# Reworked batch-0 prologue (half-tile x loads, look-ahead in the h phase, earlier weight loads) and float32r hi/lo split of the A0·A1 cross product

A Trainium2 kernel in raw Bass, reviewed for correctness before it was run.

## The reference

~~~python
import numpy as np
import jax
import jax.numpy as jnp
def _softmax(x, axis=-1):
    return jax.nn.softmax(x, axis=axis)
def _gelu(x):
    return jax.nn.gelu(x, approximate=True)
def _silu(x):
    return jax.nn.silu(x)
def _sigmoid(x):
    return jax.nn.sigmoid(x)
def _layernorm(x, axis=-1, eps=1e-05):
    m = jnp.mean(x, axis=axis, keepdims=True)
    v = jnp.var(x, axis=axis, keepdims=True)
    return (x - m) / jnp.sqrt(v + eps)
def _scatter_add(tgt, idx, src, axis=0):
    return tgt.at[idx].add(src)
def _segment_sum(src, seg, n):
    return jax.ops.segment_sum(src, seg, n)
kernel_name = 'mk_cond_resid_d2_seqx_r2_b44e0b'
def setup_inputs(seed: int=0):
    np.random.seed(seed)
    _w = jnp.asarray
    def _rec_inputs():
        import jax
        import jax.numpy as jnp
        _rk = jax.random.key(seed)
        x = -0.000125 + 0.9999 * jax.random.normal(jax.random.fold_in(_rk, 1), (8, 512, 2048), jnp.float32)
        _lenS = 512 - jax.random.randint(jax.random.fold_in(_rk, 7), (8,), 0, max(1, 512 // 4) + 1, jnp.int32)
        _lenS2 = 512 - jax.random.randint(jax.random.fold_in(_rk, 8), (8,), 0, max(1, 512 // 4) + 1, jnp.int32)
        itok_B_3_7 = jax.random.randint(jax.random.fold_in(_rk, 11), (8,), 3, 8, jnp.int32)
        itok_B_0_15 = jax.random.randint(jax.random.fold_in(_rk, 12), (8,), 0, 16, jnp.int32)
        return (x, itok_B_3_7, itok_B_0_15)
    x, itok_B_3_7, itok_B_0_15 = _rec_inputs()
    def _L0_cond_setup():
        import jax, jax.numpy as jnp
        import numpy as np
        RANK = 16
        ALPHA = 16.0
        SCALING = ALPHA / RANK
        N_ADAPTERS = 8
        IN_F = 2048
        OUT_F = 2048
        BATCH = 4
        SEQ = 1024
        key = jax.random.key(seed)
        kx, ka, kb, ki = jax.random.split(key, 4)
        x = jax.random.normal(kx, (BATCH, SEQ, IN_F), dtype=jnp.float32)
        A = jax.random.normal(ka, (N_ADAPTERS, OUT_F, RANK), dtype=jnp.float32) * 0.02
        B = jax.random.normal(kb, (N_ADAPTERS, RANK, IN_F), dtype=jnp.float32) * 0.02
        adapter_ids = jax.random.randint(ki, (BATCH,), 0, N_ADAPTERS, dtype=jnp.int32)
        return {'x': x, 'A': A, 'B': B, 'adapter_ids': adapter_ids}
    _L0_cond_all = _L0_cond_setup()
    _L0_cond_in = {k: v for k, v in _L0_cond_all.items() if k in ('A', 'B')}
    del _L0_cond_all
    def _L1_cond_setup():
        import jax, jax.numpy as jnp
        import numpy as np
        SCALING = 16.0 / 16
        key = jax.random.key(seed)
        k1, k2, k3, k4, k5 = jax.random.split(key, 5)
        B, S, D_IN, D_OUT, R, N_ADPT = (8, 1024, 2048, 2048, 16, 16)
        x = jax.random.normal(k1, (B, S, D_IN), dtype=jnp.float32)
        adapter_indices = jax.random.randint(k2, (B,), 0, N_ADPT, dtype=jnp.int32)
        W = jax.random.normal(k3, (D_IN, D_OUT), dtype=jnp.float32) * 0.02
        lora_A = jax.random.normal(k4, (N_ADPT, D_IN, R), dtype=jnp.float32) * 0.02
        lora_B = jax.random.normal(k5, (N_ADPT, R, D_OUT), dtype=jnp.float32) * 0.02
        return {'x': x, 'adapter_indices': adapter_indices, 'W': W, 'lora_A': lora_A, 'lora_B': lora_B}
    _L1_cond_all = _L1_cond_setup()
    _L1_cond_in = {k: v for k, v in _L1_cond_all.items() if k in ('W', 'lora_A', 'lora_B')}
    del _L1_cond_all
    return {'x': x, 'itok_B_3_7': itok_B_3_7, 'itok_B_0_15': itok_B_0_15, 'L0_cond_A': _L0_cond_in['A'], 'L0_cond_B': _L0_cond_in['B'], 'L1_cond_W': _L1_cond_in['W'], 'L1_cond_lora_A': _L1_cond_in['lora_A'], 'L1_cond_lora_B': _L1_cond_in['lora_B']}
def reference(x, itok_B_3_7, itok_B_0_15, L0_cond_A, L0_cond_B, L1_cond_W, L1_cond_lora_A, L1_cond_lora_B):
    import jax
    import jax.numpy as jnp
    def _L0_cond_ref(x, A, B, adapter_ids):
        import jax, jax.numpy as jnp
        import numpy as np
        RANK = 16
        ALPHA = 16.0
        SCALING = ALPHA / RANK
        N_ADAPTERS = 8
        IN_F = 2048
        OUT_F = 2048
        BATCH = 4
        SEQ = 1024
        B_sel = B[adapter_ids]
        A_sel = A[adapter_ids]
        Bx = jnp.einsum('bni,bri->bnr', x, B_sel)
        out = jnp.einsum('bnr,bor->bno', Bx, A_sel)
        return out * SCALING
    def _L1_cond_ref(x, adapter_indices, W, lora_A, lora_B):
        import jax, jax.numpy as jnp
        import numpy as np
        SCALING = 16.0 / 16
        base_out = jnp.einsum('bsi,io->bso', x, W)
        A = lora_A[adapter_indices]
        Bm = lora_B[adapter_indices]
        xr = jnp.einsum('bsi,bir->bsr', x, A)
        lora_out = jnp.einsum('bsr,bro->bso', xr, Bm)
        return base_out + lora_out * SCALING
    x = x + _L0_cond_ref(x, L0_cond_A, L0_cond_B, itok_B_3_7)
    x = x + _L1_cond_ref(x, itok_B_0_15, L1_cond_W, L1_cond_lora_A, L1_cond_lora_B)
    return x
_drawn_inputs = setup_inputs
def setup_inputs(seed=0):
    import zlib
    import numpy as np
    out = dict(_drawn_inputs(seed))
    spreads = {}
    factors = {}
    for name, (base, spread) in spreads.items():
        noise = np.random.default_rng([zlib.crc32(name.encode()), seed]).standard_normal(out[name].shape)
        drawn = base * np.exp(spread * noise) if base else spread * noise
        out[name] = jnp.asarray(drawn.astype(out[name].dtype))
    for name, factor in factors.items():
        out[name] = (out[name] * factor).astype(out[name].dtype)
    return out
~~~

## The kernel before

This version passed the check below.

~~~python
from contextlib import ExitStack
import concourse.bass as bass
from concourse import mybir
F32 = mybir.dt.float32
F32R = mybir.dt.float32r
I32 = mybir.dt.int32
ALU = mybir.AluOpType
P = 128
def lora_residual_program(nc, xT, ids0, ids1, A0, A0n, B0, W, A1, B1, yT):
    NB = ids0.shape[1]
    NA0, R, D = A0.shape
    NA1 = B1.shape[0]
    C = D // P
    N = xT.shape[3]
    HALF = C // 2
    REP = P // R
    BANDS = 4
    BAND = P // BANDS
    LEAD = 9
    with ExitStack() as ctx:
        def sb(name, shape, dt=F32):
            return ctx.enter_context(nc.sbuf_tensor(name, shape, dt))
        def pb(name, shape):
            return ctx.enter_context(nc.psum_tensor(name, shape, F32))
        def sem(name):
            return ctx.enter_context(nc.semaphore(name))
        h_hi = [sb(f"h_hi{i}", [P, C, N], F32R) for i in range(2)]
        h_lo = [sb(f"h_lo{i}", [P, C, N], F32R) for i in range(2)]
        w_raw = [sb(f"w_raw{i}", [P, C + 1, P]) for i in range(2)]
        w_hi = [sb(f"w_hi{i}", [P, C + 1, P], F32R) for i in range(2)]
        w_lo = [sb(f"w_lo{i}", [P, C, P], F32R) for i in range(2)]
        xh = [sb(f"xh{i}", [P, 2, N]) for i in range(2)]
        b_raw = sb("b_raw", [P, C, R])
        a1_raw = sb("a1_raw", [P, C, R])
        a0_raw = sb("a0_raw", [P, C, R])
        lr_stk = [sb(f"lr_stk{i}", [P, 2, 2, 2, 2, R], F32R) for i in range(2)]
        a0_rep = [sb(f"a0_rep{i}", [P, 2, REP, R]) for i in range(2)]
        g_stk = sb("g_stk", [P, 2, 2, 2, R], F32R)
        a_raw = [sb(f"a_raw{i}", [P, 2 * P]) for i in range(2)]
        a_stk = [sb(f"a_stk{i}", [P, 2 * P], F32R) for i in range(2)]
        bx_stk = sb("bx_stk", [P, N], F32R)
        xr_stk = sb("xr_stk", [P, N], F32R)
        y_out = [sb(f"y_out{i}", [P, N]) for i in range(2)]
        ids = sb("ids", [1, 2, NB], I32)
        y_ps = [pb(f"y_ps{i}", [P, N]) for i in range(2)]
        hd_ps = pb("hd_ps", [P, 2, N])
        lr_ps = pb("lr_ps", [P, N])
        g_ps = pb("g_ps", [P, R])
        ids_loaded = sem("ids_loaded")
        w_loaded = [sem(f"w_loaded{i}") for i in range(2)]
        x_loaded = [sem(f"x_loaded{i}") for i in range(2)]
        a_loaded = [sem(f"a_loaded{i}") for i in range(2)]
        b_loaded = sem("b_loaded")
        a1_loaded = sem("a1_loaded")
        a0_loaded = sem("a0_loaded")
        y_stored = [sem(f"y_stored{i}") for i in range(2)]
        w_hi_done = sem("w_hi_done")
        w_lo_done = sem("w_lo_done")
        main_done = sem("main_done")
        y_hi_added = sem("y_hi_added")
        y_done = sem("y_done")
        a0_rep_done = sem("a0_rep_done")
        lr_hi_done = sem("lr_hi_done")
        x_hi_done = sem("x_hi_done")
        prep_mm_done = sem("prep_mm_done")
        a_hi_done = sem("a_hi_done")
        a_lo_done = sem("a_lo_done")
        x_joined = sem("x_joined")
        hd_done = sem("hd_done")
        h_added = sem("h_added")
        h_hi_done = sem("h_hi_done")
        lo_done = sem("lo_done")
        g_hi_done = sem("g_hi_done")
        g_lo_done = sem("g_lo_done")
        bx_hi_done = sem("bx_hi_done")
        bx_lo_done = sem("bx_lo_done")
        bx_done = sem("bx_done")
        xr_done = sem("xr_done")
        xr_hi_done = sem("xr_hi_done")
        xr_lo_done = sem("xr_lo_done")
        xr_stacked = sem("xr_stacked")
        lr_zeroed = sem("lr_zeroed")
        g_zeroed = sem("g_zeroed")
        block = ctx.enter_context(nc.Block())
        def two(chunk):
            return bass.ds(chunk, 2)
        @block.sync
        def _(sp):
            sp.dma_start(ids[:, 0, :], ids0).then_inc(ids_loaded, 16)
            sp.dma_start(ids[:, 1, :], ids1).then_inc(ids_loaded, 16)
            sp.wait_ge(ids_loaded, 32)
            def id0(b):
                return sp.value_load(ids[0:1, 0, bass.ds(b, 1)], min_val=0, max_val=NA0 - 1)
            def id1(b):
                return sp.value_load(ids[0:1, 1, bass.ds(b, 1)], min_val=0, max_val=NA1 - 1)
            def rows_rep(dst, src):
                return dst, src.unsqueeze(0).broadcast_to([REP, R, src.shape[-1]])
            def load_w(b, j, u, a1, first=False):
                if not first:
                    sp.wait_ge(w_lo_done, b * C + j - 1)
                sp.dma_start(w_raw[u][:, 0:C, :], W[bass.ds(j, 1), :, :, :].rearrange("a p c n -> (a p) c n")
                             ).then_inc(w_loaded[u], 16)
                dst, src = rows_rep(w_raw[u][:, C, :], B1[bass.ds(a1, 1), :, bass.ds(j * P, P)]
                                    .rearrange("a r n -> (a r) n"))
                sp.dma_start(dst, src).then_inc(w_loaded[u], 16)
            def load_x(bp, j, u, first=False):
                if not first:
                    sp.wait_ge(lo_done, bp * C + j - 1)
                sp.dma_start(xh[u][:, :, :], xT[bass.ds(bp * HALF + j, 1), :, :, :]
                             .rearrange("a p c n -> (a p) c n")).then_inc(x_loaded[u], 16)
            def load_a(bp, k, u, a0, first=False):
                if not first:
                    sp.wait_ge(a_lo_done, bp * HALF + k - 1)
                dst, src = rows_rep(a_raw[u][:, :], A0[bass.ds(a0, 1), :, bass.ds(k * 2 * P, 2 * P)]
                                    .rearrange("a r n -> (a r) n"))
                sp.dma_start(dst, src).then_inc(a_loaded[u], 16)
            def load_low_rank(bp, a0, a1, first=False):
                if not first:
                    sp.wait_ge(prep_mm_done, bp * HALF)
                for dst, src, a, loaded in ((b_raw, B0, a0, b_loaded), (a1_raw, A1, a1, a1_loaded),
                                            (a0_raw, A0n, a0, a0_loaded)):
                    sp.dma_start(dst[:, :, :], src[bass.ds(a, 1), :, :, :].rearrange("a p c r -> (a p) c r")
                                 ).then_inc(loaded, 16)
            def store_y(s, u):
                sp.wait_ge(y_done, s + 1)
                sp.dma_start(yT[bass.ds(s, 1), :, :].rearrange("a p n -> (a p) n"), y_out[u][:, :]
                             ).then_inc(y_stored[u], 16)
            for u in range(2):
                sp.sem_inc(y_stored[u], 1)
            a0, a1 = id0(0), id1(0)
            load_low_rank(0, a0, a1, first=True)
            for u in range(2):
                load_x(0, u, u, first=True)
            with sp.Fori(1, HALF // 2) as jj:
                for u in range(2):
                    load_x(0, 2 * jj + u, u)
            for u in range(2):
                load_w(0, u, u, a1, first=True)
            for u in range(2):
                load_a(0, u, u, a0, first=True)
            with sp.Fori(1, HALF // 2) as kk:
                for u in range(2):
                    load_a(0, 2 * kk + u, u, a0)
            def batch(b, prep=True, first=False):
                a1_now = id1(b)
                if prep:
                    a0, a1 = id0(b + 1), id1(b + 1)
                    load_low_rank(b + 1, a0, a1)
                def slot(jj, u, kind):
                    j = 2 * jj + u
                    if not (first and isinstance(j, int) and j < 2):
                        load_w(b, j, u, a1_now)
                    if kind == "x":
                        load_x(b + 1, j, u)
                    elif kind == "h":
                        load_a(b + 1, j - HALF, u, a0)
                    if not (first and isinstance(j, int) and j < 3):
                        store_y(b * C + j - 3, 1 - u)
                ahead = 2 if first else 0
                for jj in range(ahead):
                    for u in range(2):
                        slot(jj, u, "x")
                if prep:
                    with sp.Fori(ahead, HALF // 2) as jj:
                        for u in range(2):
                            slot(jj, u, "x")
                    with sp.Fori(HALF // 2, HALF) as jj:
                        for u in range(2):
                            slot(jj, u, "h")
                else:
                    with sp.Fori(0, HALF) as jj:
                        for u in range(2):
                            slot(jj, u, None)
            batch(0, first=True)
            with sp.Fori(1, NB - 1) as b:
                batch(b)
            batch(NB - 1, prep=False)
            for s in range(NB * C - 3, NB * C):
                store_y(s, s % 2)
            for u in range(2):
                sp.wait_ge(y_stored[u], 16 * (NB * C // 2) + 1)
        @block.scalar
        def _(act):
            def split_w(s, u, first=False):
                act.wait_ge(w_loaded[u], (s - u) * 16 + 32)
                if not first:
                    act.wait_ge(main_done, s)
                act.copy(w_hi[u][:, :, :], w_raw[u][:, :, :]).then_inc(w_hi_done, 1)
            def x_step(bp, par, j, u, first=False):
                if not first:
                    act.wait_ge(prep_mm_done, bp * HALF + j - 1)
                for which, (raw, loaded) in enumerate(((b_raw, b_loaded), (a1_raw, a1_loaded))):
                    act.wait_ge(loaded, bp * 16 + 16)
                    last = act.copy(lr_stk[u][:, :, which, :, 0, :],
                                    raw[:, two(2 * j), :].unsqueeze(2).broadcast_to([P, 2, 2, R]))
                last.then_inc(lr_hi_done, 1)
                act.wait_ge(a0_loaded, bp * 16 + 16)
                act.copy(a0_rep[u][:, :, :, :],
                         a0_raw[:, two(2 * j), :].unsqueeze(2).broadcast_to([P, 2, REP, R])
                         ).then_inc(a0_rep_done, 1)
                act.wait_ge(x_loaded[u], (bp * HALF + j - u) * 8 + 16)
                act.copy(h_hi[par][:, two(2 * j), :], xh[u][:, :, :]).then_inc(x_hi_done, 1)
            def bx_split(bp):
                act.wait_ge(prep_mm_done, (bp + 1) * HALF)
                act.copy(bx_stk[0:P // 2, :], lr_ps[0:P // 2, :]).then_inc(bx_hi_done, 1)
                act.copy(g_stk[:, 1, :, 0, :], g_ps[:, :].unsqueeze(1).broadcast_to([P, 2, R])
                         ).then_inc(g_hi_done, 1)
                act.wait_ge(bx_lo_done, bp + 1)
                act.copy(bx_stk[P // 2:P, :], bx_stk[0:P // 2, :].bitcast(F32)).then_inc(bx_done, 1)
            def a_split(bp, j, u, first=False):
                n = bp * HALF + j - HALF
                act.wait_ge(a_loaded[u], (n - u) * 8 + 16)
                if not first:
                    act.wait_ge(hd_done, n - 1)
                act.copy(a_stk[u][:, :], a_raw[u][:, :]).then_inc(a_hi_done, 1)
            def h_split(bp, par, j, u):
                k = j - HALF
                act.wait_ge(h_added, bp * HALF + k + 1)
                act.copy(h_hi[par][:, two(2 * k), :], xh[u][:, :, :]).then_inc(h_hi_done, 1)
            def xr_split(b):
                act.wait_ge(xr_done, b + 1)
                act.copy(xr_stk[P // 2:P, :], lr_ps[P // 2:P, :]).then_inc(xr_hi_done, 1)
                act.wait_ge(xr_lo_done, b + 1)
                act.copy(xr_stk[0:P // 2, :], xr_stk[P // 2:P, :].bitcast(F32)).then_inc(xr_stacked, 1)
            for u in range(2):
                x_step(0, 0, u, u, first=True)
            with act.Fori(1, HALF // 2) as jj:
                for u in range(2):
                    x_step(0, 0, 2 * jj + u, u)
            for u in range(2):
                split_w(u, u, first=True)
            bx_split(0)
            for u in range(2):
                a_split(0, HALF + u, u, first=True)
                h_split(0, 0, HALF + u, u)
            xr_split(0)
            with act.Fori(HALF // 2 + 1, HALF) as jj:
                for u in range(2):
                    a_split(0, 2 * jj + u, u)
                    h_split(0, 0, 2 * jj + u, u)
            def batch(b, par, prep=True, first=False):
                def x_slot(j, u, w_split=True):
                    if w_split:
                        split_w(b * C + j + 1, 1 - u)
                    x_step(b + 1, 1 - par, j, u)
                if not first:
                    xr_split(b)
                    if prep:
                        act.wait_ge(xr_lo_done, b + 1)
                if not prep:
                    split_w(b * C + 1, 1)
                    with act.Fori(1, HALF) as jj:
                        for u in range(2):
                            split_w(b * C + 2 * jj + u, u)
                    return
                if first:
                    x_slot(0, 0, w_split=False)
                    x_slot(1, 1)
                with act.Fori(1 if first else 0, HALF // 2) as jj:
                    for u in range(2):
                        x_slot(2 * jj + u, u)
                bx_split(b + 1)
                with act.Fori(HALF // 2, HALF) as jj:
                    for u in range(2):
                        j = 2 * jj + u
                        a_split(b + 1, j, u)
                        split_w(b * C + j + 1, 1 - u)
                        h_split(b + 1, 1 - par, j, u)
            batch(0, 0, first=True)
            batch(1, 1)
            with act.Fori(1, NB // 2 - 1) as pair:
                for par in range(2):
                    batch(2 * pair + par, par)
            batch(NB - 2, 0)
            batch(NB - 1, 1, prep=False)
        @block.vector
        def _(dve):
            def split_w(s, u):
                dve.wait_ge(w_hi_done, s + 1)
                dve.tensor_tensor(w_hi[u][P // 2:P, C, :], w_raw[u][P // 2:P, C, :],
                                  w_hi[u][P // 2:P, C, :].bitcast(F32), ALU.subtract)
                dve.tensor_tensor(w_lo[u][:, :, :], w_raw[u][:, 0:C, :],
                                  w_hi[u][:, 0:C, :].bitcast(F32), ALU.subtract).then_inc(w_lo_done, 1)
            def x_step(bp, par, j, u):
                dve.wait_ge(lr_hi_done, bp * HALF + j + 1)
                for which, raw in enumerate((b_raw, a1_raw)):
                    dve.tensor_tensor(lr_stk[u][:, :, which, :, 1, :],
                                      raw[:, two(2 * j), :].unsqueeze(2).broadcast_to([P, 2, 2, R]),
                                      lr_stk[u][:, :, which, :, 0, :].bitcast(F32), ALU.subtract)
                dve.wait_ge(x_hi_done, bp * HALF + j + 1)
                dve.tensor_tensor(h_lo[par][:, two(2 * j), :], xh[u][:, :, :],
                                  h_hi[par][:, two(2 * j), :].bitcast(F32), ALU.subtract).then_inc(lo_done, 1)
            def bx_split(bp):
                dve.wait_ge(bx_hi_done, bp + 1)
                dve.tensor_tensor(bx_stk[BAND:2 * BAND, :], lr_ps[BAND:2 * BAND, :],
                                  bx_stk[BAND:2 * BAND, :].bitcast(F32), ALU.subtract).then_inc(bx_lo_done, 1)
                dve.wait_ge(g_hi_done, bp + 1)
                dve.tensor_tensor(g_stk[P // 2:P, 1, :, 0, :],
                                  g_ps[P // 2:P, :].unsqueeze(1).broadcast_to([P // 2, 2, R]),
                                  g_stk[P // 2:P, 1, :, 0, :].bitcast(F32), ALU.subtract).then_inc(g_lo_done, 1)
                dve.wait_ge(g_lo_done, bp + 1)
                dve.memset(g_ps[:, :], 0.0)
            def join_x(bp, par, j, u):
                k = j - HALF
                dve.wait_ge(lo_done, bp * C + HALF)
                dve.tensor_tensor(xh[u][:, :, :], h_hi[par][:, two(2 * k), :].bitcast(F32),
                                  h_lo[par][:, two(2 * k), :].bitcast(F32), ALU.add).then_inc(x_joined, 1)
            def a_split(bp, j, u):
                dve.wait_ge(a_hi_done, bp * HALF + j - HALF + 1)
                dve.tensor_tensor(a_stk[u][P // 2:P, :], a_raw[u][P // 2:P, :],
                                  a_stk[u][P // 2:P, :].bitcast(F32), ALU.subtract).then_inc(a_lo_done, 1)
            def h_split(bp, par, j, u):
                k = j - HALF
                n = bp * HALF + k
                dve.wait_ge(x_joined, n + 1)
                dve.wait_ge(hd_done, n + 1)
                dve.tensor_tensor(xh[u][:, :, :], hd_ps[:, :, :], xh[u][:, :, :], ALU.add).then_inc(h_added, 1)
                dve.wait_ge(h_hi_done, n + 1)
                dve.tensor_tensor(h_lo[par][:, two(2 * k), :], xh[u][:, :, :],
                                  h_hi[par][:, two(2 * k), :].bitcast(F32), ALU.subtract).then_inc(lo_done, 1)
            def xr_split(b):
                dve.wait_ge(xr_hi_done, b + 1)
                dve.tensor_tensor(xr_stk[3 * BAND:P, :], lr_ps[3 * BAND:P, :],
                                  xr_stk[3 * BAND:P, :].bitcast(F32), ALU.subtract).then_inc(xr_lo_done, 1)
                dve.wait_ge(xr_lo_done, b + 1)
                dve.memset(lr_ps[:, :], 0.0).then_inc(lr_zeroed, 1)
            def finish_y(b, par, j, u):
                s = b * C + j
                dve.wait_ge(main_done, s + 2)
                dve.wait_ge(y_stored[u], (s - u) * 8 + 1)
                one = bass.ds(j, 1)
                dve.tensor_tensor(y_out[u][:, :], y_ps[u][:, :],
                                  h_hi[par][:, one, :].rearrange("p a n -> p (a n)").bitcast(F32),
                                  ALU.add).then_inc(y_hi_added, 1)
                dve.wait_ge(y_hi_added, s + 1)
                dve.tensor_tensor(y_out[u][:, :], y_out[u][:, :],
                                  h_lo[par][:, one, :].rearrange("p a n -> p (a n)").bitcast(F32),
                                  ALU.add).then_inc(y_done, 1)
            dve.memset(g_ps[:, :], 0.0)
            dve.memset(lr_ps[:, :], 0.0).then_inc(lr_zeroed, 1)
            dve.memset(g_stk[:, :, :, :, :].bitcast(F32), 0.0).then_inc(g_zeroed, 1)
            for u in range(2):
                x_step(0, 0, u, u)
            with dve.Fori(1, HALF // 2) as jj:
                for u in range(2):
                    x_step(0, 0, 2 * jj + u, u)
            for u in range(2):
                split_w(u, u)
            bx_split(0)
            for u in range(2):
                a_split(0, HALF + u, u)
                join_x(0, 0, HALF + u, u)
                h_split(0, 0, HALF + u, u)
            xr_split(0)
            with dve.Fori(HALF // 2 + 1, HALF) as jj:
                for u in range(2):
                    j = 2 * jj + u
                    a_split(0, j, u)
                    join_x(0, 0, j, u)
                    h_split(0, 0, j, u)
            def batch(b, par, prep=True, first=False):
                def x_slot(j, u, w_split=True):
                    if w_split:
                        split_w(b * C + j + 1, 1 - u)
                    x_step(b + 1, 1 - par, j, u)
                    finish_y(b, par, j, u)
                if not first:
                    xr_split(b)
                if not prep:
                    with dve.Fori(0, HALF - 1) as jj:
                        for u in range(2):
                            j = 2 * jj + u
                            split_w(b * C + j + 1, 1 - u)
                            finish_y(b, par, j, u)
                    split_w(b * C + C - 1, 1)
                    for j in range(C - 2, C):
                        finish_y(b, par, j, j % 2)
                    return
                if first:
                    x_slot(0, 0, w_split=False)
                    x_slot(1, 1)
                with dve.Fori(1 if first else 0, HALF // 2) as jj:
                    for u in range(2):
                        x_slot(2 * jj + u, u)
                bx_split(b + 1)
                with dve.Fori(HALF // 2, HALF) as jj:
                    for u in range(2):
                        j = 2 * jj + u
                        a_split(b + 1, j, u)
                        join_x(b + 1, 1 - par, j, u)
                        split_w(b * C + j + 1, 1 - u)
                        h_split(b + 1, 1 - par, j, u)
                        finish_y(b, par, j, u)
            batch(0, 0, first=True)
            batch(1, 1)
            with dve.Fori(1, NB // 2 - 1) as pair:
                for par in range(2):
                    batch(2 * pair + par, par)
            batch(NB - 2, 0)
            batch(NB - 1, 1, prep=False)
        @block.tensor
        def _(pe):
            def low_rank_in(bp, par, j, u):
                pe.wait_ge(lr_zeroed, bp + 1)
                pe.wait_ge(lo_done, bp * C + j + 1)
                for c in range(2):
                    cols = lr_stk[u][:, c, :, :, :, :].rearrange("p w d s r -> p (w d s r)")
                    for x in (h_hi[par], h_lo[par]):
                        pe.matmul(lr_ps[:, :], cols,
                                  x[:, bass.ds(2 * j + c, 1), :].rearrange("p a n -> p (a n)"),
                                  start=False, stop=False, skip_group_check=True)
                pe.wait_ge(a0_rep_done, bp * HALF + j + 1)
                for c in range(2):
                    last = pe.matmul(g_ps[:, :], a0_rep[u][:, c, :, :].rearrange("p a r -> p (a r)"),
                                     a1_raw[:, bass.ds(2 * j + c, 1), :].rearrange("p a r -> p (a r)"),
                                     start=False, stop=False, skip_group_check=True)
                last.then_inc(prep_mm_done, 1)
            def low_rank_join(bp):
                pe.wait_ge(bx_done, bp + 1)
                pe.wait_ge(g_lo_done, bp + 1)
                pe.matmul(lr_ps[:, :], g_stk[:, :, :, :, :].rearrange("p w d s r -> p (w d s r)"), bx_stk[:, :],
                          start=False, stop=True, skip_group_check=True).then_inc(xr_done, 1)
            def h_delta(bp, j, u, first=False):
                n = bp * HALF + j - HALF
                pe.wait_ge(bx_done, bp + 1)
                pe.wait_ge(a_lo_done, n + 1)
                if not first:
                    pe.wait_ge(h_added, n)
                for c in range(2):
                    last = pe.matmul(hd_ps[:, c, :], a_stk[u][:, c * P:(c + 1) * P], bx_stk[:, :],
                                     start=True, stop=True)
                last.then_inc(hd_done, 1)
            def main(b, par, j, u, chunks):
                for c in chunks:
                    if c == 0:
                        pe.wait_ge(w_lo_done, b * C + j + 1)
                    for w, h in ((w_hi, h_hi), (w_hi, h_lo), (w_lo, h_hi)):
                        pe.matmul(y_ps[u][:, :], w[u][:, c, :], h[par][:, c, :],
                                  start=(c == 0 and w is w_hi and h is h_hi), stop=False)
            def low_rank_out(b, u):
                pe.wait_ge(xr_stacked, b + 1)
                pe.matmul(y_ps[u][:, :], w_hi[u][:, C, :], xr_stk[:, :], start=False, stop=True
                          ).then_inc(main_done, 1)
            def slot(b, par, j, u):
                pe.wait_ge(lo_done, (b + 1) * C - 1)
                main(b, par, j, u, range(C - 2))
                pe.wait_ge(lo_done, (b + 1) * C)
                main(b, par, j, u, range(C - 2, C))
                low_rank_out(b, u)
            def batch(b, par, prep=True, first=False):
                if not prep:
                    with pe.Fori(0, HALF) as jj:
                        for u in range(2):
                            slot(b, par, 2 * jj + u, u)
                    return
                if first:
                    for done, steps in ((2, (0, 1)), (3, (2, 3))):
                        slot(b, par, done, done % 2)
                        for j in steps:
                            low_rank_in(b + 1, 1 - par, j, j % 2)
                with pe.Fori(2 if first else 0, HALF // 2) as jj:
                    for u in range(2):
                        slot(b, par, 2 * jj + u, u)
                        low_rank_in(b + 1, 1 - par, 2 * jj + u, u)
                with pe.Fori(HALF // 2, HALF) as jj:
                    for u in range(2):
                        j = 2 * jj + u
                        main(b, par, j, u, range(LEAD))
                        h_delta(b + 1, j, u)
                        main(b, par, j, u, range(LEAD, C))
                        low_rank_out(b, u)
                low_rank_join(b + 1)
            pe.sem_inc(main_done, 1)
            with pe.Fori(0, HALF // 2) as jj:
                for u in range(2):
                    low_rank_in(0, 0, 2 * jj + u, u)
            low_rank_join(0)
            h_delta(0, HALF, 0, first=True)
            for k in range(HALF):
                if k + 1 < HALF:
                    h_delta(0, HALF + k + 1, (k + 1) % 2)
                pe.wait_ge(lo_done, HALF + k + 1)
                for u in range(2):
                    main(0, 0, u, u, (2 * k, 2 * k + 1))
            for u in range(2):
                low_rank_out(0, u)
            batch(0, 0, first=True)
            batch(1, 1)
            with pe.Fori(1, NB // 2 - 1) as pair:
                for par in range(2):
                    batch(2 * pair + par, par)
            batch(NB - 2, 0)
            batch(NB - 1, 1, prep=False)
_INS = ["xT", "ids0", "ids1", "A0", "A0n", "B0", "W", "A1", "B1"]
def kernel(x, itok_B_3_7, itok_B_0_15, L0_cond_A, L0_cond_B, L1_cond_W, L1_cond_lora_A, L1_cond_lora_B):
    import numpy as np
    import concourse.bacc as bacc
    from concourse.bass_utils import run_bass_kernel_spmd
    nb, n, d = x.shape
    c = d // P
    a0, b0, w, a1, b1 = (np.asarray(v) for v in (L0_cond_A, L0_cond_B, L1_cond_W, L1_cond_lora_A,
                                                 L1_cond_lora_B))
    r = a0.shape[2]
    laid = {
        "xT": np.asarray(x).transpose(0, 2, 1).reshape(nb, c // 2, 2, P, n).transpose(0, 1, 3, 2, 4)
                           .reshape(nb * c // 2, P, 2, n),
        "ids0": np.asarray(itok_B_3_7).reshape(1, nb),
        "ids1": np.asarray(itok_B_0_15).reshape(1, nb),
        "A0": a0.transpose(0, 2, 1),
        "A0n": a0.reshape(-1, c, P, r).transpose(0, 2, 1, 3),
        "B0": b0.reshape(-1, r, c, P).transpose(0, 3, 2, 1),
        "W": w.reshape(c, P, c, P).transpose(2, 1, 0, 3),
        "A1": a1.reshape(-1, c, P, r).transpose(0, 2, 1, 3),
        "B1": b1,
    }
    nc = bacc.Bacc("TRN2", target_bir_lowering=False, num_devices=1)
    arrays, args = {}, []
    for name in _INS:
        a = np.ascontiguousarray(laid[name])
        arrays[f"in_{name}"] = a
        args.append(nc.dram_tensor(f"in_{name}", a.shape, mybir.dt.from_np(a.dtype), kind="ExternalInput").ap())
    out = nc.dram_tensor("out_y", (nb * c, P, n), F32, kind="ExternalOutput").ap()
    lora_residual_program(nc, *args, out)
    got = run_bass_kernel_spmd(nc, [arrays], core_ids=[0]).results[0]["out_y"]
    return np.ascontiguousarray(got.reshape(nb, d, n).transpose(0, 2, 1))
~~~

## The change

The change shortens the start-up of the kernel. Batch 0's x arrives in single-chunk DMAs with their own semaphores, weight and adapter loads are interleaved with it, and the h phase prepares step j+1 while step j's split is pending. The small A0ᵀA1 product moves from plain fp32 to float32r: A0 is stacked as hi and lo rows and A1 as hi and lo columns. The result is then split into `g_hi` and `g_lo`, and two matmuls join it to the low-rank accumulator.

~~~diff
--- before.py
+++ after.py
@@ -33,10 +33,11 @@
         b_raw = sb("b_raw", [P, C, R])
         a1_raw = sb("a1_raw", [P, C, R])
         a0_raw = sb("a0_raw", [P, C, R])
         lr_stk = [sb(f"lr_stk{i}", [P, 2, 2, 2, 2, R], F32R) for i in range(2)]
-        a0_rep = [sb(f"a0_rep{i}", [P, 2, REP, R]) for i in range(2)]
-        g_stk = sb("g_stk", [P, 2, 2, 2, R], F32R)
+        a0_stk = [sb(f"a0_stk{i}", [P, 2, REP, R], F32R) for i in range(2)]
+        g_hi = sb("g_hi", [P, 2, 2, 2, R], F32R)
+        g_lo = sb("g_lo", [P, 2, 2, 2, R], F32R)
         a_raw = [sb(f"a_raw{i}", [P, 2 * P]) for i in range(2)]
         a_stk = [sb(f"a_stk{i}", [P, 2 * P], F32R) for i in range(2)]
         bx_stk = sb("bx_stk", [P, N], F32R)
         xr_stk = sb("xr_stk", [P, N], F32R)
@@ -44,11 +45,12 @@
         ids = sb("ids", [1, 2, NB], I32)
         y_ps = [pb(f"y_ps{i}", [P, N]) for i in range(2)]
         hd_ps = pb("hd_ps", [P, 2, N])
         lr_ps = pb("lr_ps", [P, N])
-        g_ps = pb("g_ps", [P, R])
+        g_ps = pb("g_ps", [P, 2 * R])
         ids_loaded = sem("ids_loaded")
         w_loaded = [sem(f"w_loaded{i}") for i in range(2)]
+        x0_loaded = [sem(f"x0_loaded{i}") for i in range(4)]
         x_loaded = [sem(f"x_loaded{i}") for i in range(2)]
         a_loaded = [sem(f"a_loaded{i}") for i in range(2)]
         b_loaded = sem("b_loaded")
         a1_loaded = sem("a1_loaded")
@@ -58,10 +60,11 @@
         w_lo_done = sem("w_lo_done")
         main_done = sem("main_done")
         y_hi_added = sem("y_hi_added")
         y_done = sem("y_done")
-        a0_rep_done = sem("a0_rep_done")
         lr_hi_done = sem("lr_hi_done")
+        x0_hi_done = sem("x0_hi_done")
+        x0_lo_done = sem("x0_lo_done")
         x_hi_done = sem("x_hi_done")
         prep_mm_done = sem("prep_mm_done")
         a_hi_done = sem("a_hi_done")
         a_lo_done = sem("a_lo_done")
@@ -79,9 +82,8 @@
         xr_hi_done = sem("xr_hi_done")
         xr_lo_done = sem("xr_lo_done")
         xr_stacked = sem("xr_stacked")
         lr_zeroed = sem("lr_zeroed")
-        g_zeroed = sem("g_zeroed")
         block = ctx.enter_context(nc.Block())
         def two(chunk):
             return bass.ds(chunk, 2)
         @block.sync
@@ -102,11 +104,17 @@
                              ).then_inc(w_loaded[u], 16)
                 dst, src = rows_rep(w_raw[u][:, C, :], B1[bass.ds(a1, 1), :, bass.ds(j * P, P)]
                                     .rearrange("a r n -> (a r) n"))
                 sp.dma_start(dst, src).then_inc(w_loaded[u], 16)
-            def load_x(bp, j, u, first=False):
-                if not first:
-                    sp.wait_ge(lo_done, bp * C + j - 1)
+            def load_x0(jj, first=False):
+                for u in range(2):
+                    for c in range(2):
+                        if not first:
+                            sp.wait_ge((x0_lo_done, lo_done)[c], 2 * jj + u - 1)
+                        sp.dma_start(xh[u][:, c, :], xT[bass.ds(2 * jj + u, 1), :, c, :]
+                                     .rearrange("a p n -> (a p) n")).then_inc(x0_loaded[2 * u + c], 16)
+            def load_x(bp, j, u):
+                sp.wait_ge(lo_done, bp * C + j - 1)
                 sp.dma_start(xh[u][:, :, :], xT[bass.ds(bp * HALF + j, 1), :, :, :]
                              .rearrange("a p c n -> (a p) c n")).then_inc(x_loaded[u], 16)
             def load_a(bp, k, u, a0, first=False):
                 if not first:
@@ -128,18 +136,21 @@
             for u in range(2):
                 sp.sem_inc(y_stored[u], 1)
             a0, a1 = id0(0), id1(0)
             load_low_rank(0, a0, a1, first=True)
-            for u in range(2):
-                load_x(0, u, u, first=True)
-            with sp.Fori(1, HALF // 2) as jj:
-                for u in range(2):
-                    load_x(0, 2 * jj + u, u)
-            for u in range(2):
-                load_w(0, u, u, a1, first=True)
+            load_x0(0, first=True)
+            load_x0(1)
+            load_w(0, 0, 0, a1, first=True)
+            with sp.Fori(2, HALF // 2) as jj:
+                load_x0(jj)
             for u in range(2):
                 load_a(0, u, u, a0, first=True)
-            with sp.Fori(1, HALF // 2) as kk:
+            load_w(0, 1, 1, a1, first=True)
+            load_w(0, 2, 0, a1)
+            for u in range(2):
+                load_a(0, 2 + u, u, a0)
+            load_w(0, 3, 1, a1)
+            with sp.Fori(2, HALF // 2) as kk:
                 for u in range(2):
                     load_a(0, 2 * kk + u, u, a0)
             def batch(b, prep=True, first=False):
                 a1_now = id1(b)
@@ -147,9 +158,9 @@
                     a0, a1 = id0(b + 1), id1(b + 1)
                     load_low_rank(b + 1, a0, a1)
                 def slot(jj, u, kind):
                     j = 2 * jj + u
-                    if not (first and isinstance(j, int) and j < 2):
+                    if not (first and isinstance(j, int) and j < 4):
                         load_w(b, j, u, a1_now)
                     if kind == "x":
                         load_x(b + 1, j, u)
                     elif kind == "h":
@@ -185,27 +196,36 @@
                 act.wait_ge(w_loaded[u], (s - u) * 16 + 32)
                 if not first:
                     act.wait_ge(main_done, s)
                 act.copy(w_hi[u][:, :, :], w_raw[u][:, :, :]).then_inc(w_hi_done, 1)
-            def x_step(bp, par, j, u, first=False):
+            def low_rank_split(bp, j, u, first=False):
                 if not first:
                     act.wait_ge(prep_mm_done, bp * HALF + j - 1)
                 for which, (raw, loaded) in enumerate(((b_raw, b_loaded), (a1_raw, a1_loaded))):
                     act.wait_ge(loaded, bp * 16 + 16)
-                    last = act.copy(lr_stk[u][:, :, which, :, 0, :],
-                                    raw[:, two(2 * j), :].unsqueeze(2).broadcast_to([P, 2, 2, R]))
-                last.then_inc(lr_hi_done, 1)
+                    act.copy(lr_stk[u][:, :, which, :, 0, :],
+                             raw[:, two(2 * j), :].unsqueeze(2).broadcast_to([P, 2, 2, R]))
                 act.wait_ge(a0_loaded, bp * 16 + 16)
-                act.copy(a0_rep[u][:, :, :, :],
+                act.copy(a0_stk[u][:, :, :, :],
                          a0_raw[:, two(2 * j), :].unsqueeze(2).broadcast_to([P, 2, REP, R])
-                         ).then_inc(a0_rep_done, 1)
-                act.wait_ge(x_loaded[u], (bp * HALF + j - u) * 8 + 16)
+                         ).then_inc(lr_hi_done, 1)
+            def x0_steps(jj, first=False):
+                for u in range(2):
+                    j = 2 * jj + u
+                    low_rank_split(0, j, u, first=first)
+                    for c in range(2):
+                        act.wait_ge(x0_loaded[2 * u + c], jj * 16 + 16)
+                        act.copy(h_hi[0][:, bass.ds(2 * j + c, 1), :].rearrange("p a n -> p (a n)"),
+                                 xh[u][:, c, :]).then_inc(x0_hi_done, 1)
+            def x_step(bp, par, j, u):
+                low_rank_split(bp, j, u)
+                act.wait_ge(x_loaded[u], ((bp - 1) * HALF + j - u) * 8 + 16)
                 act.copy(h_hi[par][:, two(2 * j), :], xh[u][:, :, :]).then_inc(x_hi_done, 1)
             def bx_split(bp):
                 act.wait_ge(prep_mm_done, (bp + 1) * HALF)
                 act.copy(bx_stk[0:P // 2, :], lr_ps[0:P // 2, :]).then_inc(bx_hi_done, 1)
-                act.copy(g_stk[:, 1, :, 0, :], g_ps[:, :].unsqueeze(1).broadcast_to([P, 2, R])
-                         ).then_inc(g_hi_done, 1)
+                act.copy(g_hi[:, 1, :, :, :].rearrange("p d s r -> p d (s r)"),
+                         g_ps[:, :].unsqueeze(1).broadcast_to([P, 2, 2 * R])).then_inc(g_hi_done, 1)
                 act.wait_ge(bx_lo_done, bp + 1)
                 act.copy(bx_stk[P // 2:P, :], bx_stk[0:P // 2, :].bitcast(F32)).then_inc(bx_done, 1)
             def a_split(bp, j, u, first=False):
                 n = bp * HALF + j - HALF
@@ -221,24 +241,28 @@
                 act.wait_ge(xr_done, b + 1)
                 act.copy(xr_stk[P // 2:P, :], lr_ps[P // 2:P, :]).then_inc(xr_hi_done, 1)
                 act.wait_ge(xr_lo_done, b + 1)
                 act.copy(xr_stk[0:P // 2, :], xr_stk[P // 2:P, :].bitcast(F32)).then_inc(xr_stacked, 1)
+            x0_steps(0, first=True)
+            with act.Fori(1, HALF // 2 - 1) as jj:
+                x0_steps(jj)
+            split_w(0, 0, first=True)
+            x0_steps(HALF // 2 - 1)
+            a_split(0, HALF, 0, first=True)
+            a_split(0, HALF + 1, 1, first=True)
+            bx_split(0)
+            h_split(0, 0, HALF, 0)
+            split_w(1, 1, first=True)
+            a_split(0, HALF + 2, 0)
+            h_split(0, 0, HALF + 1, 1)
+            xr_split(0)
+            with act.Fori(HALF // 2 + 1, HALF - 1) as jj:
+                for u in range(2):
+                    a_split(0, 2 * jj + u + 1, 1 - u)
+                    h_split(0, 0, 2 * jj + u, u)
+            a_split(0, C - 1, 1)
             for u in range(2):
-                x_step(0, 0, u, u, first=True)
-            with act.Fori(1, HALF // 2) as jj:
-                for u in range(2):
-                    x_step(0, 0, 2 * jj + u, u)
-            for u in range(2):
-                split_w(u, u, first=True)
-            bx_split(0)
-            for u in range(2):
-                a_split(0, HALF + u, u, first=True)
-                h_split(0, 0, HALF + u, u)
-            xr_split(0)
-            with act.Fori(HALF // 2 + 1, HALF) as jj:
-                for u in range(2):
-                    a_split(0, 2 * jj + u, u)
-                    h_split(0, 0, 2 * jj + u, u)
+                h_split(0, 0, C - 2 + u, u)
             def batch(b, par, prep=True, first=False):
                 def x_slot(j, u, w_split=True):
                     if w_split:
                         split_w(b * C + j + 1, 1 - u)
@@ -280,42 +304,61 @@
                 dve.tensor_tensor(w_hi[u][P // 2:P, C, :], w_raw[u][P // 2:P, C, :],
                                   w_hi[u][P // 2:P, C, :].bitcast(F32), ALU.subtract)
                 dve.tensor_tensor(w_lo[u][:, :, :], w_raw[u][:, 0:C, :],
                                   w_hi[u][:, 0:C, :].bitcast(F32), ALU.subtract).then_inc(w_lo_done, 1)
-            def x_step(bp, par, j, u):
+            def low_rank_split(bp, j, u):
                 dve.wait_ge(lr_hi_done, bp * HALF + j + 1)
                 for which, raw in enumerate((b_raw, a1_raw)):
                     dve.tensor_tensor(lr_stk[u][:, :, which, :, 1, :],
                                       raw[:, two(2 * j), :].unsqueeze(2).broadcast_to([P, 2, 2, R]),
                                       lr_stk[u][:, :, which, :, 0, :].bitcast(F32), ALU.subtract)
-                dve.wait_ge(x_hi_done, bp * HALF + j + 1)
+                dve.tensor_tensor(a0_stk[u][:, :, REP // 2:REP, :],
+                                  a0_raw[:, two(2 * j), :].unsqueeze(2).broadcast_to([P, 2, REP // 2, R]),
+                                  a0_stk[u][:, :, REP // 2:REP, :].bitcast(F32), ALU.subtract)
+            def x0_steps(jj):
+                for u in range(2):
+                    j = 2 * jj + u
+                    low_rank_split(0, j, u)
+                    for c in range(2):
+                        one = bass.ds(2 * j + c, 1)
+                        dve.wait_ge(x0_hi_done, 2 * j + c + 1)
+                        dve.tensor_tensor(h_lo[0][:, one, :].rearrange("p a n -> p (a n)"), xh[u][:, c, :],
+                                          h_hi[0][:, one, :].rearrange("p a n -> p (a n)").bitcast(F32),
+                                          ALU.subtract).then_inc((x0_lo_done, lo_done)[c], 1)
+            def x_step(bp, par, j, u):
+                low_rank_split(bp, j, u)
+                dve.wait_ge(x_hi_done, (bp - 1) * HALF + j + 1)
                 dve.tensor_tensor(h_lo[par][:, two(2 * j), :], xh[u][:, :, :],
                                   h_hi[par][:, two(2 * j), :].bitcast(F32), ALU.subtract).then_inc(lo_done, 1)
             def bx_split(bp):
                 dve.wait_ge(bx_hi_done, bp + 1)
                 dve.tensor_tensor(bx_stk[BAND:2 * BAND, :], lr_ps[BAND:2 * BAND, :],
                                   bx_stk[BAND:2 * BAND, :].bitcast(F32), ALU.subtract).then_inc(bx_lo_done, 1)
                 dve.wait_ge(g_hi_done, bp + 1)
-                dve.tensor_tensor(g_stk[P // 2:P, 1, :, 0, :],
-                                  g_ps[P // 2:P, :].unsqueeze(1).broadcast_to([P // 2, 2, R]),
-                                  g_stk[P // 2:P, 1, :, 0, :].bitcast(F32), ALU.subtract).then_inc(g_lo_done, 1)
+                dve.tensor_tensor(g_lo[:, 1, :, :, :].rearrange("p d s r -> p d (s r)"),
+                                  g_ps[:, :].unsqueeze(1).broadcast_to([P, 2, 2 * R]),
+                                  g_hi[:, 1, :, :, :].rearrange("p d s r -> p d (s r)").bitcast(F32),
+                                  ALU.subtract).then_inc(g_lo_done, 1)
                 dve.wait_ge(g_lo_done, bp + 1)
                 dve.memset(g_ps[:, :], 0.0)
             def join_x(bp, par, j, u):
                 k = j - HALF
                 dve.wait_ge(lo_done, bp * C + HALF)
+                dve.wait_ge(lo_done, bp * C + j - 1)
                 dve.tensor_tensor(xh[u][:, :, :], h_hi[par][:, two(2 * k), :].bitcast(F32),
                                   h_lo[par][:, two(2 * k), :].bitcast(F32), ALU.add).then_inc(x_joined, 1)
             def a_split(bp, j, u):
                 dve.wait_ge(a_hi_done, bp * HALF + j - HALF + 1)
                 dve.tensor_tensor(a_stk[u][P // 2:P, :], a_raw[u][P // 2:P, :],
                                   a_stk[u][P // 2:P, :].bitcast(F32), ALU.subtract).then_inc(a_lo_done, 1)
+            def add_delta(bp, j, u):
+                n = bp * HALF + j - HALF
+                dve.wait_ge(x_joined, n + 1)
+                dve.wait_ge(hd_done, n + 1)
+                dve.tensor_tensor(xh[u][:, :, :], hd_ps[:, :, :], xh[u][:, :, :], ALU.add).then_inc(h_added, 1)
             def h_split(bp, par, j, u):
                 k = j - HALF
                 n = bp * HALF + k
-                dve.wait_ge(x_joined, n + 1)
-                dve.wait_ge(hd_done, n + 1)
-                dve.tensor_tensor(xh[u][:, :, :], hd_ps[:, :, :], xh[u][:, :, :], ALU.add).then_inc(h_added, 1)
                 dve.wait_ge(h_hi_done, n + 1)
                 dve.tensor_tensor(h_lo[par][:, two(2 * k), :], xh[u][:, :, :],
                                   h_hi[par][:, two(2 * k), :].bitcast(F32), ALU.subtract).then_inc(lo_done, 1)
             def xr_split(b):
@@ -337,28 +380,33 @@
                                   h_lo[par][:, one, :].rearrange("p a n -> p (a n)").bitcast(F32),
                                   ALU.add).then_inc(y_done, 1)
             dve.memset(g_ps[:, :], 0.0)
             dve.memset(lr_ps[:, :], 0.0).then_inc(lr_zeroed, 1)
-            dve.memset(g_stk[:, :, :, :, :].bitcast(F32), 0.0).then_inc(g_zeroed, 1)
-            for u in range(2):
-                x_step(0, 0, u, u)
-            with dve.Fori(1, HALF // 2) as jj:
-                for u in range(2):
-                    x_step(0, 0, 2 * jj + u, u)
-            for u in range(2):
-                split_w(u, u)
+            dve.memset(g_hi[:, 0, :, :, :].bitcast(F32), 0.0)
+            dve.memset(g_lo[:, 0, :, :, :].bitcast(F32), 0.0)
+            def h0_step(j, u, ahead=True):
+                add_delta(0, j, u)
+                if ahead:
+                    a_split(0, j + 1, 1 - u)
+                    join_x(0, 0, j + 1, 1 - u)
+                h_split(0, 0, j, u)
+            x0_steps(0)
+            with dve.Fori(1, HALF // 2 - 1) as jj:
+                x0_steps(jj)
+            split_w(0, 0)
+            x0_steps(HALF // 2 - 1)
+            a_split(0, HALF, 0)
+            join_x(0, 0, HALF, 0)
             bx_split(0)
-            for u in range(2):
-                a_split(0, HALF + u, u)
-                join_x(0, 0, HALF + u, u)
-                h_split(0, 0, HALF + u, u)
+            h0_step(HALF, 0)
+            split_w(1, 1)
+            h0_step(HALF + 1, 1)
             xr_split(0)
-            with dve.Fori(HALF // 2 + 1, HALF) as jj:
-                for u in range(2):
-                    j = 2 * jj + u
-                    a_split(0, j, u)
-                    join_x(0, 0, j, u)
-                    h_split(0, 0, j, u)
+            with dve.Fori(HALF // 2 + 1, HALF - 1) as jj:
+                for u in range(2):
+                    h0_step(2 * jj + u, u)
+            h0_step(C - 2, 0)
+            h0_step(C - 1, 1, ahead=False)
             def batch(b, par, prep=True, first=False):
                 def x_slot(j, u, w_split=True):
                     if w_split:
                         split_w(b * C + j + 1, 1 - u)
@@ -388,8 +436,9 @@
                         j = 2 * jj + u
                         a_split(b + 1, j, u)
                         join_x(b + 1, 1 - par, j, u)
                         split_w(b * C + j + 1, 1 - u)
+                        add_delta(b + 1, j, u)
                         h_split(b + 1, 1 - par, j, u)
                         finish_y(b, par, j, u)
             batch(0, 0, first=True)
             batch(1, 1)
@@ -408,19 +457,20 @@
                     for x in (h_hi[par], h_lo[par]):
                         pe.matmul(lr_ps[:, :], cols,
                                   x[:, bass.ds(2 * j + c, 1), :].rearrange("p a n -> p (a n)"),
                                   start=False, stop=False, skip_group_check=True)
-                pe.wait_ge(a0_rep_done, bp * HALF + j + 1)
                 for c in range(2):
-                    last = pe.matmul(g_ps[:, :], a0_rep[u][:, c, :, :].rearrange("p a r -> p (a r)"),
-                                     a1_raw[:, bass.ds(2 * j + c, 1), :].rearrange("p a r -> p (a r)"),
+                    last = pe.matmul(g_ps[:, :], a0_stk[u][:, c, :, :].rearrange("p a r -> p (a r)"),
+                                     lr_stk[u][:, c, 1, 0, :, :].rearrange("p s r -> p (s r)"),
                                      start=False, stop=False, skip_group_check=True)
                 last.then_inc(prep_mm_done, 1)
             def low_rank_join(bp):
                 pe.wait_ge(bx_done, bp + 1)
                 pe.wait_ge(g_lo_done, bp + 1)
-                pe.matmul(lr_ps[:, :], g_stk[:, :, :, :, :].rearrange("p w d s r -> p (w d s r)"), bx_stk[:, :],
-                          start=False, stop=True, skip_group_check=True).then_inc(xr_done, 1)
+                for g in (g_hi, g_lo):
+                    last = pe.matmul(lr_ps[:, :], g[:, :, :, :, :].rearrange("p w d s r -> p (w d s r)"),
+                                     bx_stk[:, :], start=False, stop=True, skip_group_check=True)
+                last.then_inc(xr_done, 1)
             def h_delta(bp, j, u, first=False):
                 n = bp * HALF + j - HALF
                 pe.wait_ge(bx_done, bp + 1)
                 pe.wait_ge(a_lo_done, n + 1)
@@ -453,10 +503,11 @@
                         for u in range(2):
                             slot(b, par, 2 * jj + u, u)
                     return
                 if first:
-                    for done, steps in ((2, (0, 1)), (3, (2, 3))):
-                        slot(b, par, done, done % 2)
+                    low_rank_in(b + 1, 1 - par, 0, 0)
+                    for j, steps in ((2, (1, 2)), (3, (3,))):
+                        slot(b, par, j, j % 2)
                         for j in steps:
                             low_rank_in(b + 1, 1 - par, j, j % 2)
                 with pe.Fori(2 if first else 0, HALF // 2) as jj:
                     for u in range(2):
@@ -473,18 +524,18 @@
             pe.sem_inc(main_done, 1)
             with pe.Fori(0, HALF // 2) as jj:
                 for u in range(2):
                     low_rank_in(0, 0, 2 * jj + u, u)
+            h_delta(0, HALF, 0, first=True)
             low_rank_join(0)
-            h_delta(0, HALF, 0, first=True)
             for k in range(HALF):
                 if k + 1 < HALF:
                     h_delta(0, HALF + k + 1, (k + 1) % 2)
                 pe.wait_ge(lo_done, HALF + k + 1)
                 for u in range(2):
                     main(0, 0, u, u, (2 * k, 2 * k + 1))
-            for u in range(2):
-                low_rank_out(0, u)
+                    if k + 1 == HALF:
+                        low_rank_out(0, u)
             batch(0, 0, first=True)
             batch(1, 1)
             with pe.Fori(1, NB // 2 - 1) as pair:
                 for par in range(2):
~~~

## The check

The check is the build for the chip, then a run in the instruction-level simulator with its race detector on. The run must end, and the outputs must be finite and agree with the reference within bounds. The ways it can end:

A. it passes
B. a data race: two accesses to the same memory (SBUF, PSUM or DRAM) that nothing orders, a PSUM bank conflict among them
C. a semaphore race: a wait that different increments can meet, or an increment or clear that is not ordered with a wait and can change what the wait sees
D. deadlock or hang: instructions wait on each other for ever, whether the build finds the cycle, the simulator stops, or the run times out
E. NaN or inf turns up in an output or on the way
F. wrong values: finite, but they differ from the reference by more than the check allows
G. a read of memory that was never written or still holds another tile's data, or an access out of bounds
H. the build refuses the kernel: no space, an operand or instruction that the hardware rules do not allow, or a check of the builder such as low-precision accumulation
I. the chip stops the program with an error

## The review, before the run

Sizes used: NB=8, C=16, HALF=8, R=16, REP=8, N=512.

**x loads, batch 0.** `load_x0` rewrites `xh[u][:, c, :]` after `(x0_lo_done, lo_done)[c]` reaches j-1. Each semaphore rises once per j, so step j-2 has been consumed. The ACT read is covered because DVE first waits for `x0_hi_done` at 2j+c+1. ACT waits `jj * 16 + 16` on four separate semaphores, with one DMA in flight on each. `lo_done` still gains 8+8 per batch. `x_loaded` and `x_hi_done` now start at batch 1, and both waits use `bp - 1`: for bp=2, j=0 the wait is 80, which is 64+16.

**Low-rank operands.** `lr_hi_done` now follows the `a0_stk` copy. DVE waits on it, and PE waits on `lo_done`, so dropping `a0_rep_done` loses no order. Reuse is held by `prep_mm_done` at `bp * HALF + j - 1`. `a0_raw` is now also read by DVE, and its reload waits for all eight preparation matmuls, which follow those reads.

**Cross product.** `g_ps` rows 0–63 hold A0_hi and rows 64–127 A0_lo; columns are A1_hi then A1_lo. `bx_stk` has hi and lo bands in both halves, so each half of the contraction sees all of bx. Slots s=0 and s=1 sum to the whole product. Only `[:, 0]` of `g_hi` and `g_lo` needs zeroing, and `[:, 1]` is fully written. The memsets precede `g_lo_done` in DVE order. `g_ps` is cleared after `g_lo_done`, and PE returns to it only after `lr_zeroed`, which is later.

**Join.** Both matmuls use `start=False, stop=True`. The Trainium skill's PSUM page says the last-matmul flag has no observable effect, so the second accumulates. `xr_done` sits on the second.

**Look-ahead in h.** `join_x(j+1)` now runs before `h_split(j)`, so the old indirect ordering of the `xh` rewrite is gone. The added `dve.wait_ge(lo_done, bp * C + j - 1)` replaces it. Called for j+1 it needs j, and exactly j increments precede it on DVE, so it cannot block itself. `add_delta` waits `x_joined` and `hd_done`. `h_split` sees the sum through `h_added` and `h_hi_done`. `hd_ps` is rewritten only after `h_added >= n`.

**Deadlock trace.**
- ACT runs `a_split` 8 and 9, `bx_split`, `h_split(8)`, `split_w(1)`, `a_split(10)`, `h_split(9)`, `xr_split`. DVE consumes them in a compatible order.
- PE's `h_delta(9)` needs `a_lo_done` 2 and `h_added` 1, both produced before DVE's `h_split(8)`.
- SP's `load_w(0, 2, 0)` needs `w_lo_done` 1, set before `x0_steps(3)`. `load_a(0, 2..3)` need 1 and 2. `load_w(0, 3, 1)` needs `w_lo_done` 2, from `split_w(1, 1)`. None waits on a later SP command.
- With the steps before them, the loops over 5 and 6 plus the tails cover j=8..15 once on ACT and DVE. `a_split(15)` waits 64 on `a_loaded[1]`, which is four loads.
- In batch 0, `low_rank_in(1, 0)` before slot 2 needs only the first `x_step`. The inner `for j in steps` shadows j after `slot` has used it.

**Weights and y.** Slots skip j<4 because all four loads were already issued. `main_done` 2 comes after every matmul on `w_hi[0]` and `w_lo[0]`. `finish_y(0)` may overlap PE on `y_ps[1]`, a different bank. Slot 2 waits `w_lo_done` 3, which follows `finish_y(0)` on DVE.

**Space and rules.** SBUF comes to 211,008 bytes per partition against about 208 KiB. `g_ps` is 128 bytes in its own bank. Each new DVE operation has at most one PSUM input and starts at partition 0. Its patterns have at most three free dimensions, as before.

**Least trust.** The float32r `g_ps` matmul with only 32 moving columns, and the thin SBUF margin, deserve the least. No rule shown forbids either. hi/lo terms keep the numerics close to fp32.

A 88%, B 4%, C 1%, D 2%, E 0.5%, F 2%, G 0.5%, H 1.5%, I 0.5%.

Forecast: A

## The result

The version passed the check.

## An earlier try

An earlier version of this change failed with a data race:

~~~text
RaceCondition: Single-core race (core 0)
WRITE(xh0) without proper synchronization with prior op READ(xh0) which is DVE instruction #55, but this WRITE is only synchronized with DVE instructions through #54.
Prior Instruction I-2137 : DVE TensorTensor wait:S[h_hi_done]>=1 out=[dt.float32r@h_lo0_set:[[8192, 128], [1, 1024]]] in=[dt.float32@xh0_set:[[1024, 128], [1, 1024]], dt.float32@h_hi0_set:[[8192, 128], [1, 1024]]] op=AluOpType.subtract  update:S[lo_done]++1
Current Instruction I-2147 : DVE TensorTensor wait:S[lo_done]>=8 out=[dt.float32@xh0_set:[[1024, 128], [1, 1024]]] in=[dt.float32@h_hi0_set+2048:[[8192, 128], [1, 1024]], dt.float32@h_lo0_set+2048:[[8192, 128], [1, 1024]]] op=AluOpType.add  update:S[x_joined]++1
~~~

From that version to this one:

~~~diff
--- before.py
+++ after.py
@@ -343,6 +343,7 @@
             def join_x(bp, par, j, u):
                 k = j - HALF
                 dve.wait_ge(lo_done, bp * C + HALF)
+                dve.wait_ge(lo_done, bp * C + j - 1)
                 dve.tensor_tensor(xh[u][:, :, :], h_hi[par][:, two(2 * k), :].bitcast(F32),
                                   h_lo[par][:, two(2 * k), :].bitcast(F32), ALU.add).then_inc(x_joined, 1)
             def a_split(bp, j, u):
~~~

## Why

The version passed, so the question is what holds at the places where the schedule moved.

**Rewriting `xh` in the look-ahead.** The earlier try decides this one. In `h0_step`, `join_x(0, 0, j + 1, 1 - u)` overwrites the `xh` buffer whose last reader is `h_split(j - 1)`, also on DVE. The old prologue ran `join_x(j)` after `h_split(j - 1)`. That step waited on `x_joined` from `join_x(j - 1)`, which stands after `h_split(j - 2)`, so the order came indirectly.

The look-ahead puts `join_x(j)` before `h_split(j - 1)`. The `x_joined` wait in `add_delta(j - 1)` therefore reaches one instruction too short. The tool says so: the write "is only synchronized with DVE instructions through #54", while the read is #55.

The operands identify the trips. The reader uses `h_lo0` and `h_hi0` without an offset and waits `h_hi_done` >= 1, so k is 0 and j is 8. The writer reads at +2048, which is chunk 4, so k is 2 and j is 10.

PE does not help either. `h_delta(9)` supplies the `hd_done` of 2 and is issued before PE's first wait for `lo_done` 9. The surviving old wait, `dve.wait_ge(lo_done, bp * C + HALF)`, asks for only 8, and the x phase alone meets that.

**Why the added bound is exact.** `dve.wait_ge(lo_done, bp * C + j - 1)` asks for 9 at j=10: eight x steps plus `h_split(8)`. By the count, one less would be 8 and add nothing. One more would be 10, which needs `h_split(9)`; that stands after `join_x(10)` in DVE order, so DVE would wait for itself. Neither variant was run. In the steady batches `join_x(j)` follows `h_split(j - 1)`, so the wait is met by a step further back.

**`lo_done` keeps its meaning.** `x0_steps` makes two DVE writes to `h_lo` per step but increments `(x0_lo_done, lo_done)[c]`. `lo_done` thus rises once per step, on the second chunk, and still gains 16 per batch. Incrementing it on both chunks would release `load_x`, `join_x` and PE early (not run).

**Shifted bases.** Batch 0 no longer touches `x_loaded` or `x_hi_done`, and both waits use `bp - 1`. For bp=2, j=0 the load wait is 80, which is 64 from batch 1 plus 16. Keeping `bp` would ask for increments not yet due (not run).

**The cross product.** Rows 0–63 of `g_ps` come from A0 hi and rows 64–127 from A0 lo. `bx_stk` carries the same 64 rows in both halves, so each half meets the whole of Bx. The `s` slots of `g_hi` and `g_lo` take A1 hi and A1 lo and add onto the matching rows of `lr_ps`. Only `[:, 0]` needs zeros. Those memsets precede `g_lo_done` in the DVE stream, and `low_rank_join` waits for it.

**Dropped `a0_rep_done`.** `lr_hi_done` now follows the `a0_stk` copy. DVE waits for it before its subtracts, and PE waits for `lo_done`, which follows those subtracts.

**Not settled.** The earlier report names one race, and removing that one left none that this run reports. No run leaves out any other part of the change. The numeric margin is not shown.

## On a chip

The pass does not show that a chip rounds float32r as the simulator does, on which the hi/lo splits lean; nothing shown covers that rounding. The `start=False` matmuls into `lr_ps` and `g_ps` rest on the memset-to-zero idiom, which the Trainium skill's PSUM page accepts for trn2 whatever the written bits hold. Whether the earlier try's unordered write would have spoilt data on silicon is not run.

## The review in hindsight

The forecast was right. The deciding step was "Called for j+1 it needs j, and exactly j increments precede it on DVE, so it cannot block itself". Its count settles both directions, the order the wait gives and self-blocking, though the sentence states only the second. The earlier try confirms that the added wait carries the ordering.

Two things are weaker. "the old indirect ordering of the `xh` rewrite is gone" does not name a wait that gave that ordering, such as the `x_joined` wait of the step between. Naming it would have shown that the look-ahead leaves the chain exactly one DVE instruction short. The review also put least trust in the float32r matmul and the SBUF margin, while the only failure shown arose at `join_x`. Its SBUF total of 211,008 bytes does add up from the declarations.

## What to carry to other kernels

When software pipelining moves a producer ahead of the previous step's last reader, list the buffer reuses that were ordered only through some other step's wait. Recompute which instruction each remaining wait reaches. Program order on one engine did not satisfy the race detector here: the overwrite needed a semaphore wait reaching at least as far as the reader. Count the new threshold both ways, since by the counts at `join_x(10)` one lower adds no order and one higher waits on an instruction behind itself.
